# A change to a kernel

A Trainium2 kernel in raw Bass. Each change is traced through the code before it is run; then its result is given, and at the end why.

## The inputs

From the reference program:

~~~python
kernel_name = 'mk_lm_tower_d1_tok_ids1024_r4_fee1c9'
_drawn_inputs = setup_inputs
def setup_inputs(seed: int=0):
    np.random.seed(seed)
    _w = jnp.asarray
    def _rec_inputs():
        import jax
        import jax.numpy as jnp
        _rk = jax.random.key(seed)
        x = jax.random.randint(jax.random.fold_in(_rk, 1), (8, 256), 0, 31993, jnp.int32)
        return x
    x = _rec_inputs()
    def _L0_tok_setup():
        import jax, jax.numpy as jnp
        import numpy as np
        VOCAB_SIZE = 8000
        EMBED_DIM = 256
        def _trunc_normal(key, shape, lo=-3.0, hi=3.0):
            return jax.random.truncated_normal(key, lo, hi, shape, dtype=jnp.float32)
        key = jax.random.key(seed)
        k_x, k_w = jax.random.split(key)
        x = jax.random.randint(k_x, (4, 512), 0, VOCAB_SIZE, dtype=jnp.int64 if jax.config.read('jax_enable_x64') else jnp.int32)
        embeddings = _trunc_normal(k_w, (VOCAB_SIZE, EMBED_DIM))
        return {'x': x, 'embeddings': embeddings}
    _L0_tok_all = _L0_tok_setup()
    _L0_tok_in = {k: v for k, v in _L0_tok_all.items() if k in ('embeddings',)}
    del _L0_tok_all
    def _L0_attn_setup():
        import jax, jax.numpy as jnp
        import numpy as np
        N_HEADS = 16
        def _rotate_half(t):
            shp = t.shape
            t2 = t.reshape(*shp[:-1], shp[-1] // 2, 2)
            return jnp.stack((-t2[..., 1], t2[..., 0]), axis=-1).reshape(shp)
        key = jax.random.key(seed)
        k1, k2, k3 = jax.random.split(key, 3)
        B, N, D = (2, 512, 256)
        x = jax.random.normal(k1, (B, N, D), dtype=jnp.float32)
        w_qkv = jax.random.normal(k2, (D, 3 * D), dtype=jnp.float32) * D ** (-0.5)
        w_proj = jax.random.normal(k3, (D, D), dtype=jnp.float32) * D ** (-0.5)
        return {'x': x, 'w_qkv': w_qkv, 'w_proj': w_proj}
    _L0_attn_all = _L0_attn_setup()
    _L0_attn_in = {k: v for k, v in _L0_attn_all.items() if k in ('w_qkv', 'w_proj')}
    del _L0_attn_all
    def _L0_ffn_setup():
        import jax, jax.numpy as jnp
        import numpy as np
        B, S, H, E = (2, 2048, 256, 8)
        SCALE = 0.5
        key = jax.random.key(seed)
        k1, k2 = jax.random.split(key)
        x = jax.random.normal(k1, (B, S, H), dtype=jnp.float32)
        gate_w = jax.random.normal(k2, (E, H), dtype=jnp.float32) * 0.02
        coeff = SCALE * (1.0 + 0.05 * jnp.arange(E, dtype=jnp.float32))
        expert_w = coeff[:, None, None] * jnp.eye(H, dtype=jnp.float32)
        return {'x': x, 'gate_w': gate_w, 'expert_w': expert_w}
    _L0_ffn_all = _L0_ffn_setup()
    _L0_ffn_in = {k: v for k, v in _L0_ffn_all.items() if k in ('gate_w', 'expert_w')}
    del _L0_ffn_all
    return {'x': x, 'L0_tok_embeddings': _L0_tok_in['embeddings'], 'L0_attn_w_qkv': _L0_attn_in['w_qkv'], 'L0_attn_w_proj': _L0_attn_in['w_proj'], 'L0_ffn_gate_w': _L0_ffn_in['gate_w'], 'L0_ffn_expert_w': _L0_ffn_in['expert_w']}
def setup_inputs(seed=0):
    import zlib
    import numpy as np
    out = dict(_drawn_inputs(seed))
    spreads = {}
    factors = {}
    for name, (base, spread) in spreads.items():
        noise = np.random.default_rng([zlib.crc32(name.encode()), seed]).standard_normal(out[name].shape)
        drawn = base * np.exp(spread * noise) if base else spread * noise
        out[name] = jnp.asarray(drawn.astype(out[name].dtype))
    for name, factor in factors.items():
        out[name] = (out[name] * factor).astype(out[name].dtype)
    return out
~~~

## The kernel

This version passes the check below. Parts that the changes do not touch are left out, as marked.

~~~python
from contextlib import ExitStack
import numpy as np
import concourse.bass as bass
from concourse import mybir
F32 = mybir.dt.float32
F32R = mybir.dt.float32r
I32 = mybir.dt.int32
U32 = mybir.dt.uint32
ALU = mybir.AluOpType
ACT = mybir.ActivationFunctionType
AX = mybir.AxisListType
P = 128
# ... lines 13 to 15 left out
N_EXP = 8
STACKS = 3
VALS = 3
ROUTED = 6
BLOCKS = ROUTED * 2 + N_EXP - 1
PAIRS = (BLOCKS + 1) // 2
REGION = (ROUTED * 2 + 1) * P
NOWHERE = 1 << 30
def rope_tables(n, hd):
# ... lines 25 to 29 left out
    both = np.stack([cos, sin], axis=1).astype(np.float32)
    return np.ascontiguousarray(both.reshape(n // P, P, 2, hd).transpose(1, 0, 2, 3))
def position_tables(n_rows):
# ... lines 33 to 35 left out
    flat = [e, e * REGION - 1, np.arange(ROUTED * 2) * P, (e[None, :] <= e[:, None]).reshape(-1), j,
            (j[:, None] * P + e[None, :] * REGION).reshape(-1), e * n_rows]
    flat = np.concatenate(flat)[None, :].repeat(P, 0)
    return np.ascontiguousarray(np.concatenate([flat, p + 1, p + P * np.arange(ROUTED * 2)[None, :]], 1).astype(np.float32))
def tower(nc, x, emb, w_qkv, w_proj, gate_w, expert_w, rope, ramp, out):
    NB, N, _ = out.shape
    V, D = emb.shape
    HD = rope.shape[3]
    NH = D // HD
    NT = N // P
    C = D // P
    GROUPS = NH // 4
    SCALE = float(HD) ** -0.5
    KS = 3 * HD
    KM = KS + 2
    assert NT == 2 and C == 2 and NH == 16 and HD == 16 and NB % 2 == 0
    with ExitStack() as ctx:
# ... lines 53 to 56 left out
        def sem(name):
            return ctx.enter_context(nc.semaphore(name))
        rope_sb = sb("rope_sb", [P, NT, 2, HD])
        tables = sb("tables", [P, ramp.shape[1]])
        at = np.cumsum([0, N_EXP, N_EXP, ROUTED * NT, N_EXP * N_EXP, BLOCKS, BLOCKS * N_EXP, N_EXP, 1, ROUTED * NT])
        ramp_sb, tab_start, tab_full, tab_lower, tab_block, tab_row, tab_column, tab_next, tab_ids = [
            tables[:, int(a):int(z)] for a, z in zip(at, at[1:])]
# ... lines 64 to 76 left out
        ids = sb("ids", [P, NB * NT], I32)
        h0 = sb("h0", [P, NB * NT, D])
# ... lines 79 to 85 left out
        ROW = 2 * D + 4
        with ExitStack() as late:
            def over(name, shape, dt=F32):
                return late.enter_context(nc.sbuf_tensor(name, shape, dt))
            blank = over("blank", [P, ROW])
            blank_at = over("blank_at", [P, N_EXP], U32)
            n_rows = over("n_rows", [P, N_EXP])
            fuller = over("fuller", [P, N_EXP, ROUTED * NT])
# ... lines 94 to 107 left out
            block_column = over("block_column", [P, BLOCKS], I32)
            result = [over(f"result{i}", [P, 2, D]) for i in range(2)]
            res = over("res", [P, NT, D])
        rope_a = sb("rope_a", [P, NT, 2 * NH, HD])
        rope_b = sb("rope_b", [P, NT, 2 * NH, HD])
        qk = sb("qk", [P, NT, 4, HD, 8])
        parts = sb("parts", [P, 2, 4, N], F32R)
        Q_LOW, Q_HIGH, K_HIGH, K_LOW = range(4)
        with nc.sbuf_tensor("ew_raw", [P, C, N_EXP * D], F32) as ew_raw:
            pass
        late_stacks = sb("late_stacks", [P, 8, 2, N], F32R)
        stacks = [sb(f"stacks{i}", [P, 8, 2, N], F32R) for i in range(2)] + [late_stacks]
        vals = [sb(f"vals{i}", [P, NT, NH, STRIP]) for i in range(VALS)]
        block_high = [stacks[0][:, 2 * i, :, :].rearrange("p j n -> p (j n)") for i in range(2)]
        block_low = [stacks[0][:, 2 * i + 1, :, :].rearrange("p j n -> p (j n)") for i in range(2)]
        neg_max = sb("neg_max", [P, 2, NT, 8])
# ... lines 124 to 130 left out
        o_rs = sb("o_rs", [P, NT, NH])
        o_n = sb("o_n", [P, NT, NH, HD])
# ... lines 133 to 145 left out
        ends = [tab_start] + [sb(f"ends{b}", [P, N_EXP])[:, :] for b in range(ROUTED)]
        row_no = sb("row_no", [P, NT])
        row_at = sb("row_at", [P, ROUTED, NT], U32)
# ... lines 149 to 156 left out
        wide_raw = ew_raw[:, :, :].rearrange("p c n -> p (c n)")
        fetched = [[wide_raw[:, (2 * i + j) * ROW:(2 * i + j + 1) * ROW] for j in range(2)] for i in range(3)]
        sorted_rows = nc.dram_tensor("sorted_rows", [N_EXP * REGION, ROW], F32, kind="Internal").ap()
# ... lines 160 to 169 left out
        ids_in, rope_in, wp_in, ew_in, gw_in = map(sem, "ids_in rope_in wp_in ew_in gw_in".split())
        wqkv_in = [sem(f"wqkv_in{c}") for c in range(C)]
        gathered = [sem(f"gathered{b}") for b in range(NB)]
        h_zero, filled, pool_filled, ident_ok, identr_ok = map(sem, "h_zero filled pool_filled ident_ok identr_ok".split())
        wqkv_h_ok, wqkv_l_ok, wp_h_ok, wp_l_ok = map(sem, "wqkv_h_ok wqkv_l_ok wp_h_ok wp_l_ok".split())
        ew_h_ok, ew_l_ok, gw_h_ok, gw_l_ok = map(sem, "ew_h_ok ew_l_ok gw_h_ok gw_l_ok".split())
        f_stats, f_moments, f_var, f_rstd, f_normed = map(sem, "f_stats f_moments f_var f_rstd f_normed".split())
        xt_ps, xh_ok, xl_ok, v_ps, v_ok, qk_ps = map(sem, "xt_ps xh_ok xl_ok v_ps v_ok qk_ps".split())
        roped, rotated, qkt_ps, qkh_ok, qkl_ok, ones_ok = map(
            sem, "roped rotated qkt_ps qkh_ok qkl_ok ones_ok".split())
        ones_in = sem("ones_in")
        stack_in = sem("stack_in")
        s_ps, max_ok, mh_ok, ml_ok, mt_ps, mt_ok = map(sem, "s_ps max_ok mh_ok ml_ok mt_ps mt_ok".split())
        m_in = [sem("m_in0"), sem("m_in1")]
        t_ps, exp_ok, o_ps, o_ok = map(sem, "t_ps exp_ok o_ps o_ok".split())
        ot_ps, ors_ok, on_ok, ont_ps, oh_ok, ol_ok, proj_ps, h1_ok = map(
            sem, "ot_ps ors_ok on_ok ont_ps oh_ok ol_ok proj_ps h1_ok".split())
        g_stats, g_moments, g_var, g_rstd, g_normed, base_ok = map(
            sem, "g_stats g_moments g_var g_rstd g_normed base_ok".split())
        yt_ps, yh_ok, yl_ok, gate_ps, gate_ok, gatet_ps, score_ok, top_ok, at_ok, mask_ok = map(
            sem, "yt_ps yh_ok yl_ok gate_ps gate_ok gatet_ps score_ok top_ok at_ok mask_ok".split())
        exp_ps, acc_ok, res_ok, out_ok = map(sem, "expert_ps acc_ok res_ok out_ok".split())
        upper_ok, every_ok, blank_ok, row_ids_ok = map(sem, "upper_ok every_ok blank_ok row_ids_ok".split())
        place_ps, place_ok, placed_ok, ends_ok, row_no_ok, row_at_ok = map(
            sem, "place_ps place_ok placed_ok ends_ok row_no_ok row_at_ok".split())
        blank_at_ok, plan_ok, blanks_out = map(sem, "blank_at_ok plan_ok blanks_out".split())
        rows_out = [sem("rows_out0"), sem("rows_out1")]
        block_in = [sem(f"block_in{i}") for i in range(3)]
        bt_ps, bh_ok, bl_ok, block_ps, block_ok = map(sem, "bt_ps bh_ok bl_ok block_ps block_ok".split())
        routed_out = [sem("routed_out0"), sem("routed_out1")]
        SLOTS = 16
        VISITS = 8
        UNITS = 8
        FRONT = dict(stats=-8, norm=-6, x=-5, x_low=-4, qk0=-3, qk1=-1, rotate0=-2, rotate1=0, t0=1, low0=2, t1=3, low1=4, v=5)
        EARLY = dict(stats=-8, norm=-6, x=-5, x_low=-4, qk0=-3, qk1=-2, rotate0=-2, rotate1=-1, t0=0, low0=1, t1=1, low1=2, v=3)
        SECOND = dict(stats=-13, norm=-13, x=-12, x_low=-11, qk0=-10, qk1=-9, rotate0=-9, rotate1=-8, t0=-6, low0=-5, t1=-5,
# ... lines 206 to 211 stand in the diff
            return k < 4
        def front(k, what):
# ... lines 214 to 220 stand in the diff
            return 0 <= b + k < NB
        def steps(step):
            for b in range(-3, NB + 2):
                step(b, b % 2)
        def front_bank(k, t):
            return e_bank if early(k) and t == 1 else f_bank
        def first(b):
            return b == -2
        def second(b):
            return b == -1
        def score_pair(b, v):
            return t_pair if b == 0 and v % 2 else s_pair
        def maxima_slot(b):
            return 9 if b < 3 else 11
        def place(h):
            return 64 * (h % 2), h // 2
        def head(h):
            return 8 * (h % 2) + h // 2
        expert_banks = [e_bank, f_bank] + s_bank
        turn_bank = [f_bank, e_bank]
# ... lines 241 to 249 stand in the diff
        def fetches(m):
            return sum(16 * len(blocks_of(i)) for i in range(m % 3, m + 1, 3))
# ... lines 252 to 261 stand in the diff
            if value > 0:
                engine.wait_ge(semaphore, value)
        block = ctx.enter_context(nc.Block())
        @block.sync
        def _(sp):
            sp.sem_inc(out_ok, 16)
            sp.dma_start(ids[:, :], x).then_inc(ids_in, 16)
            for c in range(C):
                sp.dma_start(wqkv_raw[:, c, :], w_qkv[c * P:(c + 1) * P, :]).then_inc(wqkv_in[c], 16)
            sp.dma_start(rope_sb[:, :, :, :], rope).then_inc(rope_in, 16)
            sp.dma_start(tables[:, :], ramp).then_inc(rope_in, 16)
            sp.dma_start(gw_raw[:, :, :], gate_w).then_inc(gw_in, 16)
# ... lines 274 to 280 stand in the diff
                    r = 64 * half + KS
                    sp.dma_start(stacks[b % STACKS][r:r + 2, 4 * u:4 * u + 4, 0, :].bitcast(F32),
                                 max_rows[8 * half:8 * half + 8, u, :].bitcast(F32)).then_inc(m_in[u], 16)
            def restack(b):
                wait(sp, qkl_ok, b * NT + NT)
# ... lines 286 to 299 stand in the diff
                    sp.wait_ge(blanks_out, 16 * N_EXP)
                    for i in range(2):
                        sp.wait_ge(rows_out[i], 16 * NT * ROUTED // 2)
                if m >= 3:
                    sp.wait_ge(routed_out[(m - 3) % 2], sent(m - 3))
                for j in blocks_of(m):
                    row = sp.value_load(block_row[0:1, j:j + 1], min_val=0, max_val=N_EXP * REGION - P)
                    sp.dma_start(fetched[m % 3][j % 2], sorted_rows[bass.ds(row, P), :]).then_inc(block_in[m % 3], 16)
            def store(b):
# ... lines 309 to 319 stand in the diff
                    maximum(b + 1, 0)
# ... lines 321 to 326 stand in the diff
            def ones_rows(i):
# ... lines 328 to 334 stand in the diff
            for m in (PAIRS - 2, PAIRS - 1):
                sp.wait_ge(routed_out[m % 2], sent(m))
        @block.gpsimd
        def _(pool):
            g = nc.gpsimd
            pool.sem_inc(res_ok, 1)
# ... lines 341 to 355 left out
                                .broadcast_to([P, NT, ROW - 2 * D]), 0.0, None, ALU.add).then_inc(row_ids_ok, 1)
            def send_rows(b):
                wait(pool, row_at_ok, b + 1)
                wait(pool, row_ids_ok, b + 1)
                wait(pool, base_ok, b + 1)
                for t in range(NT):
# ... lines 362 to 373 stand in the diff
            def send_results(m):
                wait(pool, block_ok, m + 1)
                for j in blocks_of(m):
                    g.indirect_dma_start(out.rearrange("b n d -> (b n) d"),
                                         bass.IndirectOffsetOnAxis(ap=fetched[m % 3][j % 2][:, 2 * D:2 * D + 1].bitcast(U32), axis=0),
                                         result[m % 2][:, j % 2, :], None, bounds_check=NB * N - 1,
                                         oob_is_err=False).then_inc(routed_out[m % 2], 16)
            def gather(b):
                for j in range(b * NT, (b + 1) * NT):
                    pool.wait_ge(h_zero, b + 1)
                    g.indirect_dma_start(h0[:, j, :], None, emb, bass.IndirectOffsetOnAxis(ap=ids[:, j:j + 1], axis=0),
# ... lines 385 to 406 left out
            def finish(b):
                wait(pool, acc_ok, (b - ROUTED) * 16 + 17)
                wait(pool, out_ok, (b - ROUTED) * 16 + 16)
                g.tensor_tensor(res[:, :, :], acc[:, 0, :, :], acc[:, 1, :, :], ALU.add).then_inc(res_ok, 1)
            def expert_weights(ks):
                for k in ks:
                    pool.wait_ge(ew_h_ok, k + 1)
                    w = slice(k % 4 * 2 * D, (k % 4 + 1) * 2 * D)
                    g.tensor_tensor(ew_l[:, k // 4, w], ew_raw[:, k // 4, w], ew_h[:, k // 4, w].bitcast(F32),
                                    ALU.subtract).then_inc(ew_l_ok, 1)
# ... lines 417 to 420 left out
            def step(b, p):
                for s in range(SLOTS):
                    g_at = SLOTS * b + s
# ... lines 424 to 426 left out
                    for k in batches(front, "stats", g_at):
                        f_rs_of(k)
                    for k in batches(post, "stats", g_at):
                        g_rs_of(k)
                    for k in batches(post, "g_norm", g_at):
                        residuals(k)
                    for k in range(ROUTED):
                        if g_at == place_at(k):
                            number_rows(k)
                            send_rows(k)
                            if k == ROUTED - 1:
                                send_blanks()
# ... lines 439 to 445 stand in the diff
                    if s == 6 and b == -2:
                        gather(2)
                        gather(3)
                    if s == 6 and b in (-1, 0):
                        gather(2 * b + 6)
# ... lines 451 to 458 stand in the diff
            gather(1)
            steps(step)
        @block.tensor
        def _(pe):
            mm = nc.tensor.matmul
# ... lines 464 to 496 left out
            def qk_transpose(b, t):
# ... lines 498 to 501 left out
                else:
                    wait(pe, qkh_ok, b * NT + 1)
                    wait(pe, qkl_ok, b * NT + 1)
                wait(pe, rotated, b * NT + t + 1)
                for i in range(4):
# ... lines 507 to 522 stand in the diff
                wait(pe, ml_ok, b * 2 + u + 1)
                for t in range(NT):
                    m = tr(o_bank[0:16, N + t * P:N + (t + 1) * P].bitcast(F32R),
                           max_parts[:, u, t, :, :, :].rearrange("p i a j -> p (i a j)"), ident_r[:, :])
                m.then_inc(mt_ps, 1)
            def t_scores_wait(b, v, half):
                if v == 0 and b == 0:
# ... lines 530 to 536 stand in the diff
                    wait(pe, m_in[v // 4], b * 32 + 32)
                wait(pe, exp_ok, b * NH + 2 * v + half - 1)
            def t_scores_tile(b, v, half, c):
                r, pair = place(2 * v + half)
                m = mm(t_pair[:, half, c * N:(c + 1) * N], stacks[b % STACKS][r:r + KM, pair, 1, c * P:(c + 1) * P],
                       stacks[b % STACKS][r:r + KM, pair, 0, :], start=True, stop=True)
                if c == NT - 1:
                    m.then_inc(t_ps, 1)
            def visit(b, v):
# ... lines 546 to 553 stand in the diff
                        if here(b, 1):
                            scores_tile(b + 1, v, 1 - half, i)
            def outs_free(b, g):
                if g == 0:
                    wait(pe, mt_ok, b * 2 + 2)
                elif here(b, 1):
# ... lines 560 to 562 left out
            def outputs(b, g):
                wait(pe, exp_ok, b * NH + 4 * g + 4)
# ... lines 565 to 574 left out
            def o_transpose(b, t):
# ... lines 576 to 578 left out
                elif not last(b):
# ... lines 580 to 583 left out
            def on_transpose(b):
                wait(pe, on_ok, b * NT + NT)
                for c in range(C):
                    for t in range(NT):
                        k = (c * NT + t) * P
                        m = tr(m_bank[:, k:k + P],
                               o_n[:, t, c * NH // C:(c + 1) * NH // C, :].rearrange("p h d -> p (h d)"), ident[:, :])
# ... lines 591 to 604 left out
            def gate(b, p):
# ... lines 606 to 618 left out
            def experts(b, p, n):
                banks, k = expert_banks, b - ROUTED
                u, t = n // NT, n % NT
                if k == 0 and n == 0:
                    wait(pe, block_ok, PAIRS)
# ... lines 624 to 628 left out
            def count_places(b):
# ... lines 630 to 633 left out
                    wait(pe, qkl_ok, 4 * NT)
                wait(pe, row_at_ok, b)
                wait(pe, mask_ok, b * NT + NT)
                mm(e_bank[:, 0:N_EXP], upper[:, :], mask[:, p, 0, :], start=True, stop=True)
                mm(e_bank[:, N_EXP:2 * N_EXP], upper[:, :], mask[:, p, 1, :], start=True, stop=False)
                mm(e_bank[:, N_EXP:2 * N_EXP], every[:, :], mask[:, p, 0, :], start=False, stop=True)
# ... lines 640 to 646 stand in the diff
                    wait(pe, v_ok, NB)
                if m == 1:
                    wait(pe, row_at_ok, ROUTED)
                for j in blocks_of(m):
                    for c in range(C):
                        k = (j % 2 * C + c) * P
                        i = tr(turn_bank[m % 2][:, k:k + P], fetched[m % 3][j % 2][:, c * P:(c + 1) * P], ident[:, :])
                i.then_inc(bt_ps, 1)
# ... lines 655 to 665 stand in the diff
                                lambda c: ew_h[:, c, bass.ds(w, D)], lambda c: ew_l[:, c, bass.ds(w, D)])
                i.then_inc(block_ps, 1)
            def step(b, p):
                for s in range(SLOTS):
                    g_at = SLOTS * b + s
                    if s % 2 == 0:
                        visit(b, s // 2)
                    if here(b, 0) and s == 3:
                        max_transpose(b, 1)
                    if here(b, 1) and s == maxima_slot(b + 1):
                        max_transpose(b + 1, 0)
                    for k in batches(post, "o1", g_at):
                        if not last(k):
# ... lines 679 to 681 left out
                    for k in batches(post, "proj", g_at):
                        if last(k):
# ... lines 684 to 686 left out
                    for k in batches(post, "gate", g_at):
                        gate(k, k % 2)
                    for k in batches(post, "gate_t", g_at):
# ... lines 690 to 700 left out
                    if here(b, -1) and s == 1:
                        outputs(b - 1, 3)
                    if here(b, 0) and s in (5, 9, 13):
                        outputs(b, (s - 5) // 4)
                    for k in range(ROUTED):
                        if g_at == place_at(k):
                            count_places(k)
# ... lines 708 to 714 stand in the diff
                    for k in batches(post, "o0", g_at):
                        o_transpose(k, 0)
                        if last(k):
                            o_transpose(k, 1)
                    for k in batches(post, "proj", g_at):
                        if not last(k):
# ... lines 721 to 726 left out
        def _(act):
# ... lines 728 to 732 left out
            def values(b):
                wait(act, v_ps, b + 1)
                copy(vals[b % VALS][:, :, :, 0:HD], f_bank[:, :].rearrange("p (t h d) -> p t h d", t=NT, h=NH)).then_inc(v_ok, 1)
# ... lines 736 to 743 left out
            def exp(b, v):
                if v % 2 == 0:
                    wait(act, o_ps, b * GROUPS + v // 2 - 1)
                for half in range(2):
                    wait(act, t_ps, b * NH + 2 * v + half + 1)
                    nc.scalar.activation(probs[:, (2 * v + half) % RING, :, :].rearrange("p c n -> p (c n)"), t_pair[:, half, :],
# ... lines 750 to 761 left out
            def block_top(m):
                n = len(blocks_of(m)) * D
# ... lines 764 to 769 left out
            def expert_weights(k):
                if k == 0:
                    act.wait_ge(ew_in, 16)
                w = slice(k % 4 * 2 * D, (k % 4 + 1) * 2 * D)
                copy(ew_h[:, k // 4, w], ew_raw[:, k // 4, w]).then_inc(ew_h_ok, 1)
            def step(b, p):
                for s in range(SLOTS):
                    g_at = SLOTS * b + s
                    if here(b, 0) and s % 2 == 0:
                        exp(b, s // 2)
                    if here(b, 0) and s == 3:
                        max_row(b, 1)
                    if here(b, -1) and s == 1:
# ... lines 783 to 785 left out
                    if here(b, 0) and s in (6, 10, 14):
# ... lines 787 to 794 left out
                    if here(b, 1) and s == maxima_slot(b + 1):
                        max_row(b + 1, 0)
                    for k in batches(post, "y", g_at):
                        y_high(k, k % 2)
                    for k in batches(post, "gate", g_at):
                        gate_row(k)
# ... lines 801 to 808 stand in the diff
                        act.wait_ge(gw_in, 16)
                        copy(gw_parts[:, :, 0, :], gw_raw[:, :, :]).then_inc(gw_h_ok, 1)
            for c in range(C):
                act.wait_ge(wqkv_in[c], 16)
                copy(wqkv_h[:, c, :], wqkv_raw[:, c, :]).then_inc(wqkv_h_ok, 1)
            act.wait_ge(filled, VALS)
            steps(step)
        @block.vector
        def _(dve):
            v = nc.vector
            def norm_stats(b, src, st, mv, stats, moments):
                for t in range(NT):
                    v.bn_stats(st[:, t, :], src(t)).then_inc(stats, 1)
                for t in range(NT):
                    wait(dve, stats, b * NT + t + 1)
# ... lines 824 to 837 left out
            def rotate(b, t):
# ... lines 839 to 841 left out
                src = front_bank(b, t)[:, :].rearrange("p (h d) -> p h d", d=HD)
                cos = rope_sb[:, t, 0:1, :].broadcast_to([P, 2 * NH, HD])
                v.tensor_tensor(rope_a[:, t, :, :], src, cos, ALU.mult).then_inc(roped, 1)
                swap = front_bank(b, t)[:, :].rearrange("p (h i two) -> p h i two", two=2, i=HD // 2)[:, :, :, ::-1]
                sin = rope_sb[:, t, 1:2, :].broadcast_to([P, 2 * NH, HD]).rearrange("p h (i two) -> p h i two", two=2)
                v.tensor_tensor(rope_b[:, t, :, :].rearrange("p h (i two) -> p h i two", two=2), swap, sin,
                                ALU.mult).then_inc(roped, 1)
            def qk_low(b, t):
                wait(dve, qkh_ok, b * NT + t + 1)
                v.tensor_tensor(parts[:, :, Q_LOW:K_LOW + 1:K_LOW - Q_LOW, t * P:(t + 1) * P].rearrange("p i k n -> p k i n"),
                                front_bank(b, t)[:, :].rearrange("p (k i n) -> p k i n", k=2, i=2),
# ... lines 853 to 865 stand in the diff
                v.tensor_tensor(max_parts[:, u, :, :, 1, :], whole,
                                max_parts[:, u, :, :, 0, :].bitcast(F32), ALU.subtract).then_inc(ml_ok, 1)
            def o_norm(b, t):
                wait(dve, ot_ps, b * NT + t + 1)
                o = strips_bank(b, t)[:, :].rearrange("p (h s) -> p h s", s=STRIP)
                v.reciprocal(o_rs[:, t, :], o[:, :, HD]).then_inc(ors_ok, 1)
                wait(dve, ors_ok, b * NT + t + 1)
                v.tensor_tensor(o_n[:, t, :, :], o[:, :, 0:HD],
                                o_rs[:, t, :].rearrange("p (h o) -> p h o", o=1).broadcast_to([P, NH, HD]),
                                ALU.mult).then_inc(on_ok, 1)
            def o_low(b):
# ... lines 877 to 880 left out
            def residual(b):
# ... lines 882 to 896 left out
            def y_low(b, p):
# ... lines 898 to 901 left out
            def choose(b, p):
                wait(dve, gatet_ps, b + 1)
                both = m_bank[:, N:N + NT * 2 * N_EXP].rearrange("p (t a e) -> p t e a", t=NT, a=2)
                v.tensor_reduce(score[:, :, :], both, AX.X, ALU.add).then_inc(score_ok, 1)
# ... lines 906 to 914 left out
            def find_rows(b):
# ... lines 916 to 926 left out
                v.tensor_reduce(row_no[:, :], placed[:, :, :], AX.X, ALU.add).then_inc(row_no_ok, 1)
                wait(dve, row_no_ok, b + 1)
                v.tensor_copy(row_at[:, b, :], row_no[:, :]).then_inc(row_at_ok, 1)
            def plan_blocks():
# ... lines 931 to 935 left out
                wait(dve, ends_ok, ROUTED)
                v.tensor_scalar(blank_at[:, :], ends[ROUTED], tab_next, None, ALU.add).then_inc(blank_at_ok, 1)
                v.tensor_tensor(n_rows[:, :], ends[ROUTED], tab_start, ALU.subtract).then_inc(plan_ok, 1)
                dve.wait_ge(plan_ok, 1)
                v.tensor_tensor(fuller[:, :, :], per_expert(n_rows[:, :], ROUTED * NT),
                                tab_full.rearrange("p (o k) -> p o k", o=1).broadcast_to([P, N_EXP, ROUTED * NT]),
                                ALU.is_gt).then_inc(plan_ok, 1)
                dve.wait_ge(plan_ok, 2)
                v.tensor_reduce(n_blocks[:, :], fuller[:, :, :], AX.X, ALU.add).then_inc(plan_ok, 1)
                dve.wait_ge(plan_ok, 3)
                v.tensor_tensor(lower[:, :, :], tab_lower.rearrange("p (a e) -> p a e", e=N_EXP),
                                n_blocks[:, :].rearrange("p (o e) -> p o e", o=1).broadcast_to([P, N_EXP, N_EXP]),
                                ALU.mult).then_inc(plan_ok, 1)
                dve.wait_ge(plan_ok, 4)
                v.tensor_reduce(block_end[:, :], lower[:, :, :], AX.X, ALU.add).then_inc(plan_ok, 1)
                dve.wait_ge(plan_ok, 5)
                v.tensor_tensor(block_start[:, :], block_end[:, :], n_blocks[:, :], ALU.subtract).then_inc(plan_ok, 1)
                v.tensor_tensor(ended[:, :, :], per_block(block_end[:, :]), block_no, ALU.is_le).then_inc(plan_ok, 1)
                dve.wait_ge(plan_ok, 6)
                v.tensor_tensor(begun[:, :, :], per_block(block_start[:, :]), block_no, ALU.is_le).then_inc(plan_ok, 1)
                v.tensor_scalar(shift[:, :], block_start[:, :], -float(P), n_rows[:, 0:1], ALU.mult, ALU.subtract).then_inc(plan_ok, 1)
                dve.wait_ge(plan_ok, 8)
                v.tensor_tensor(owner[:, :, :], begun[:, :, :], ended[:, :, :], ALU.subtract).then_inc(plan_ok, 1)
                dve.wait_ge(plan_ok, 9)
                v.tensor_tensor(first_row[:, :, :], tab_row.rearrange("p (j e) -> p j e", e=N_EXP), per_block(shift[:, :]),
                                ALU.add).then_inc(plan_ok, 1)
                dve.wait_ge(plan_ok, 11)
                v.tensor_tensor(owned_row[:, :, :], first_row[:, :, :], owner[:, :, :], ALU.mult).then_inc(plan_ok, 1)
                v.tensor_tensor(owned_column[:, :, :], owner[:, :, :], per_block(tab_column), ALU.mult).then_inc(plan_ok, 1)
                dve.wait_ge(plan_ok, 12)
                v.tensor_reduce(row_sum[:, :], owned_row[:, :, :], AX.X, ALU.add).then_inc(plan_ok, 1)
                dve.wait_ge(plan_ok, 14)
                v.tensor_scalar(block_row[:, :], row_sum[:, :], n_rows[:, 0:1], None, ALU.add).then_inc(plan_ok, 1)
                v.tensor_reduce(column_sum[:, :], owned_column[:, :, :], AX.X, ALU.add).then_inc(plan_ok, 1)
                dve.wait_ge(plan_ok, 16)
                v.tensor_copy(block_column[:, :], column_sum[:, :]).then_inc(plan_ok, 1)
            def block_rest(m):
                n = len(blocks_of(m)) * D
# ... lines 974 to 977 left out
            def block_result(m):
                n = len(blocks_of(m))
# ... lines 980 to 982 left out
                both = wide_raw[:, 2 * (m % 3) * ROW:2 * (m % 3 + 1) * ROW].rearrange("p (j r) -> p j r", j=2)
                v.tensor_tensor(result[m % 2][:, 0:n, :], s_bank[m % 2][:, 0:n * D].rearrange("p (j d) -> p j d", d=D),
                                both[:, 0:n, D:2 * D], ALU.add).then_inc(block_ok, 1)
            def select(b, p, n):
                banks, k = expert_banks, b - ROUTED
# ... lines 988 to 1004 left out
            def weights_low(w_l, raw, w_h, done):
                v.tensor_tensor(w_l, raw, w_h.bitcast(F32), ALU.subtract).then_inc(done, 1)
# ... lines 1007 to 1013 left out
            def step(b, p):
                for s in range(SLOTS):
                    g_at = SLOTS * b + s
                    if here(b, 1) and s % 2:
                        maximum(b + 1, s // 2)
                        if s == 7:
                            max_split(b + 1, 0)
# ... lines 1021 to 1027 stand in the diff
                    if here(b, -2) and not routed(b - 2) and s > 0 and unit_in(b, s - 1) is not None:
                        select(b - 2, p, unit_in(b, s - 1))
                    for k in batches(front, "stats", g_at):
                        f_norm_a(k)
                        if k == 0:
                            qkv_weights_low()
# ... lines 1034 to 1043 left out
                        for k in batches(front, f"low{t}", g_at):
                            qk_low(k, t)
                    for t in range(NT):
                        for k in batches(post, f"norm{t}", g_at):
                            o_norm(k, t)
                    for k in batches(post, "o_low", g_at):
# ... lines 1050 to 1056 stand in the diff
                    for k in batches(post, "choose", g_at):
                        choose(k, k % 2)
                    for k in range(ROUTED):
                        if g_at == place_at(k):
                            find_rows(k)
                            if k == ROUTED - 1:
                                plan_blocks()
# ... lines 1064 to 1070 stand in the diff
                v.memset(h0[:, b * NT:(b + 1) * NT, :], 0.0).then_inc(h_zero, 1)
            v.memset(ones[:, :], 1.0).then_inc(ones_ok, 1)
            dve.wait_ge(ident_ok, 1)
            v.tensor_copy(ident_r[:, :], ident[:, :]).then_inc(identr_ok, 1)
            for i in range(VALS):
                v.memset(vals[i][:, :, :, HD:STRIP], 0.0).then_inc(h_zero, 1)
            dve.wait_ge(h_zero, NB + VALS)
            for i in range(VALS):
                v.memset(vals[i][:, :, :, HD:HD + 1], 1.0).then_inc(filled, 1)
            steps(step)
def kernel(x, L0_tok_embeddings, L0_attn_w_qkv, L0_attn_w_proj, L0_ffn_gate_w, L0_ffn_expert_w):
# ... lines 1082 to 1087 left out
    arrays = {
# ... lines 1089 to 1093 left out
        "expert_w": rows(np.asarray(L0_ffn_expert_w).transpose(2, 0, 1).reshape(d, -1)),
# ... lines 1095 to 1104 left out
~~~

## The check

Each version is built for the chip and then run in the instruction-level simulator with its race detector on. The run must end, and the outputs must be finite and agree with the reference within bounds. A version can fail by a data race, a semaphore race, a deadlock, NaN or inf, wrong values, a read of memory that it has not written, or a refusal by the build. The simulator fills memory that was never written with NaN and refuses most reads of bytes that still belong to an earlier tile.

## Change 1, to the kernel above

~~~diff
--- before.py
+++ after.py
@@ -206,6 +206,7 @@
                       low1=-4, v=-3)
         POST = dict(o0=2, o1=4, norm0=3, norm1=5, on=6, o_low=7, proj=8, residual=9, stats=10, g_norm=11,
                     y=12, y_low=13, gate=14, gate_t=15, choose=15)
+        QUICK = dict(POST, o_low=6, proj=7, residual=8, stats=8, g_norm=9, y=10, y_low=10, gate=11, gate_t=12, choose=12)
         LAST = dict(o0=2, o1=2, norm0=3, norm1=3, on=4, o_low=5, proj=6, residual=7, stats=7, g_norm=8,
                     y=9, y_low=10, gate=11, gate_t=12, choose=12)
         def early(k):
@@ -214,7 +215,7 @@
             table = SECOND if k == 1 else EARLY if early(k) else FRONT
             return SLOTS * (k - 2) + table[what]
         def post(k, what):
-            return SLOTS * (k + 1) + (LAST if last(k) else POST)[what]
+            return SLOTS * (k + 1) + (LAST if last(k) else QUICK if k == ROUTED - 1 else POST)[what]
         def batches(when, what, g):
             return [k for k in range(NB) if when(k, what) == g]
         def here(b, k):
@@ -241,9 +242,12 @@
         def routed(b):
             return b < ROUTED
         def place_at(b):
-            return SLOTS * (b + 2) + 2
+            return SLOTS * (b + 1) + 13 if b == ROUTED - 1 else SLOTS * (b + 2) + 2
+        TURNS = (5, 7, 9, 11, 13, 15, 16, 17, 18, 19, 20)
         def turn_at(m):
-            return SLOTS * (NB - 1) + 11 + m
+            return SLOTS * (NB - 1) + TURNS[m]
+        def product_at(m):
+            return turn_at(m + 1)
         PLAN = 17
         def blocks_of(m):
             return range(2 * m, min(2 * m + 2, BLOCKS))
@@ -252,10 +256,12 @@
         def sent(m):
             return sum(16 * len(blocks_of(i)) for i in range(m % 2, m + 1, 2))
         def unit_in(b, s):
-            slots = tuple(range(6, 14)) if b == NB else tuple(range(0, NH, 2))
+            slots = tuple(range(4, 12)) if b == NB else tuple(range(0, NH, 2))
             return slots.index(s) if s in slots else None
         def last(b):
             return b == NB - 1
+        def tight(b):
+            return b in (ROUTED - 1, NB - 1)
         def strips_bank(b, t):
             return t_bank[0] if last(b) and t == 1 else m_bank
         def wait(engine, semaphore, value):
@@ -274,7 +280,6 @@
             for b in range(2):
                 sp.wait_ge(gathered[b], 16 * NT)
             sp.dma_start(wp_raw, w_proj.rearrange("(c p) n -> p c n", p=P)).then_inc(wp_in, 16)
-            sp.dma_start(ew_raw[:, :, :], expert_w).then_inc(ew_in, 16)
             def maximum(b, u):
                 wait(sp, mt_ok, b * 2 + u + 1)
                 for half in range(2):
@@ -286,14 +291,19 @@
                 wait(sp, t_ps, (b - STACKS) * NH + NH)
                 for half in range(2):
                     r = 64 * half
-                    both = stacks[b % STACKS][r:r + HD, :, :, :].bitcast(F32)
+                    both = stacks[b % STACKS][r:r + KS:3, :, :, :].bitcast(F32)
                     sp.dma_start(both.rearrange("d j k n -> d j (k n)"),
                                  parts[:, half, Q_HIGH:K_HIGH + 1, :].bitcast(F32)).then_inc(stack_in, 16)
                     for i, (q_part, k_part) in enumerate(((Q_LOW, K_HIGH), (Q_HIGH, K_LOW))):
                         for k, part in enumerate((q_part, k_part)):
-                            at = r + (i + 1) * HD
-                            sp.dma_start(stacks[b % STACKS][at:at + HD, :, k, :].bitcast(F32),
+                            sp.dma_start(stacks[b % STACKS][r + i + 1:r + KS:3, :, k, :].bitcast(F32),
                                          parts[:, half, part, :].bitcast(F32)).then_inc(stack_in, 16)
+            def send_blanks():
+                sp.wait_ge(blank_ok, 2)
+                sp.wait_ge(blank_at_ok, 1)
+                for e in range(N_EXP // 2, N_EXP):
+                    row = sp.value_load(blank_at[0:1, e:e + 1], min_val=0, max_val=N_EXP * REGION - P)
+                    sp.dma_start(sorted_rows[bass.ds(row, P), :], blank[:, :]).then_inc(blanks_out, 16)
             def fetch(m):
                 if m == 0:
                     sp.wait_ge(plan_ok, PLAN)
@@ -309,11 +319,11 @@
                 wait(sp, res_ok, b - ROUTED + 2)
                 sp.dma_start(out[b].rearrange("(t p) d -> p t d", p=P), res[:, :, :]).then_inc(out_ok, 16)
             def step(b, p):
+                if b == NB - 2:
+                    wait(sp, t_ps, b * NH)
+                    sp.dma_start(ew_raw[:, :, :], expert_w).then_inc(ew_in, 16)
                 if here(b, 0):
                     maximum(b, 1)
-                if b == 0:
-                    sp.wait_ge(ew_l_ok, 8)
-                    ones_rows(2)
                 if here(b, 2):
                     restack(b + 2)
                 if here(b, 1):
@@ -321,6 +331,8 @@
                 if b == NB - 1:
                     for m in range(PAIRS):
                         fetch(m)
+                if b == NB - 2:
+                    send_blanks()
                 if here(b, -2) and not routed(b - 2):
                     store(b - 2)
             sp.wait_ge(ones_ok, 1)
@@ -328,7 +340,7 @@
                 for half in range(2):
                     r = 64 * half + KS
                     sp.dma_start(stacks[i][r:r + 2, :, 1, :].bitcast(F32), ones[:, :]).then_inc(ones_in, 16)
-            for i in range(2):
+            for i in range(STACKS):
                 ones_rows(i)
             steps(step)
             sp.wait_ge(out_ok, 16 * (NB - ROUTED + 1))
@@ -362,12 +374,13 @@
                     g.indirect_dma_start(sorted_rows, bass.IndirectOffsetOnAxis(ap=row_at[:, b, t:t + 1], axis=0),
                                          rows[b % 2][:, t, :], None, bounds_check=N_EXP * REGION - 1,
                                          oob_is_err=False).then_inc(rows_out[b % 2], 16)
-            def send_blanks():
+            def make_blank():
                 g.memset(blank[:, 0:2 * D], 0.0).then_inc(blank_ok, 1)
                 g.memset(blank[:, 2 * D:ROW].bitcast(I32), NOWHERE).then_inc(blank_ok, 1)
+            def send_blanks():
                 pool.wait_ge(blank_ok, 2)
                 pool.wait_ge(blank_at_ok, 1)
-                for e in range(N_EXP):
+                for e in range(N_EXP // 2):
                     g.indirect_dma_start(sorted_rows, bass.IndirectOffsetOnAxis(ap=blank_at[:, e:e + 1], axis=0),
                                          blank[:, :], None, bounds_check=N_EXP * REGION - 1,
                                          oob_is_err=False).then_inc(blanks_out, 16)
@@ -439,7 +452,7 @@
                     if s == 0 and here(b, -3) and not routed(b - 3):
                         finish(b - 3)
                     for m in range(PAIRS):
-                        if g_at == turn_at(m) + 1:
+                        if g_at == product_at(m):
                             send_results(m)
                     if s == 8 and b == -1:
                         upper_triangle()
@@ -451,8 +464,10 @@
                         gather(2 * b + 7)
                     if s == 6 and b == -1:
                         gate_weights()
-                    if s % 2 and b == -1:
-                        expert_weights([s // 2])
+                    if b == NB - 2 and s >= 8:
+                        expert_weights([s - 8])
+                    if b == NB - 2 and s == 0:
+                        make_blank()
                 if b == NB + 1:
                     finish(b - 2)
             gather(0)
@@ -507,16 +522,15 @@
                     m = tr(front_bank(b, t)[:, i * P:(i + 1) * P], qk[:, t, i, :, :].rearrange("p d j -> p (d j)"),
                            ident[:, :])
                 m.then_inc(qkt_ps, 1)
-            def scores_wait(b, v, half):
+            def scores_wait(b, v):
                 if v == 0:
                     wait(pe, stack_in, b * 160 + 160)
-                done = 2 * v - 2 if b == 0 else b * NH + 2 * v
-                wait(pe, max_ok, done - half)
+                wait(pe, max_ok, v - 1 if b == 0 else b * VISITS + v)
             def scores_tile(b, v, half, t):
                 r, pair = place(2 * v + half)
                 m = mm(score_pair(b, v)[:, half, t * N:(t + 1) * N], stacks[b % STACKS][r:r + KS, pair, 0, t * P:(t + 1) * P],
                        stacks[b % STACKS][r:r + KS, pair, 1, :], start=True, stop=True)
-                if t == NT - 1:
+                if half == 0 and t == NT - 1:
                     m.then_inc(s_ps, 1)
             def max_transpose(b, u):
                 wait(pe, o_ok, (b - 1) * GROUPS + (4 if u else 1 if maxima_slot(b) == 9 else 2))
@@ -530,7 +544,7 @@
                     pe.wait_ge(ones_in, 64)
                     pe.wait_ge(wp_l_ok, 1)
                     pe.wait_ge(gw_l_ok, 1)
-                    pe.wait_ge(max_ok, NH)
+                    pe.wait_ge(max_ok, VISITS)
                 if v == 0 and b == 2:
                     pe.wait_ge(ones_in, 96)
                 if v % 4 == 0:
@@ -546,8 +560,8 @@
                 for half in range(2):
                     if here(b, 0):
                         t_scores_wait(b, v, half)
-                    if here(b, 1):
-                        scores_wait(b + 1, v, 1 - half)
+                    if here(b, 1) and half == 0:
+                        scores_wait(b + 1, v)
                     for i in range(NT):
                         if here(b, 0):
                             t_scores_tile(b, v, half, i)
@@ -640,7 +654,12 @@
                 for t in range(NT):
                     m = mm(e_bank[:, 2 * N_EXP:3 * N_EXP], every[:, :], mask[:, p, t, :], start=(t == 0), stop=(t == NT - 1))
                 m.then_inc(place_ps, 1)
+            columns = {}
             def turn_blocks(m):
+                if m == 0:
+                    pe.wait_ge(plan_ok, PLAN)
+                for j in blocks_of(m):
+                    columns[j] = pe.value_load(block_column[0:1, j:j + 1], min_val=0, max_val=(N_EXP - 1) * D)
                 wait(pe, block_in[m % 3], fetches(m))
                 wait(pe, bl_ok, m - 1)
                 if m == 0:
@@ -655,11 +674,11 @@
             def block_products(m):
                 if m == 0:
                     pe.wait_ge(ew_l_ok, 8)
-                    wait(pe, max_ok, NB * NH)
+                    wait(pe, max_ok, NB * VISITS)
                 wait(pe, bl_ok, m + 1)
                 wait(pe, block_ok, m - 1)
                 for j in blocks_of(m):
-                    w = pe.value_load(block_column[0:1, j:j + 1], min_val=0, max_val=(N_EXP - 1) * D)
+                    w = columns.pop(j)
                     i = product(s_bank[m % 2][:, j % 2 * D:(j % 2 + 1) * D],
                                 lambda c: block_high[m % 2][:, (j % 2 * C + c) * P:(j % 2 * C + c + 1) * P],
                                 lambda c: block_low[m % 2][:, (j % 2 * C + c) * P:(j % 2 * C + c + 1) * P],
@@ -708,7 +727,8 @@
                     for m in range(PAIRS):
                         if g_at == turn_at(m):
                             turn_blocks(m)
-                        if g_at == turn_at(m) + 1:
+                    for m in range(PAIRS):
+                        if g_at == product_at(m):
                             block_products(m)
                     if here(b, -2) and not routed(b - 2) and unit_in(b, s) is not None:
                         experts(b - 2, p, unit_in(b, s))
@@ -801,8 +821,8 @@
                     for m in range(PAIRS):
                         if g_at == turn_at(m):
                             block_top(m)
-                    if second(b) and s % 2:
-                        expert_weights(s // 2)
+                    if b == NB - 2 and s >= 8:
+                        expert_weights(s - 8)
                     if first(b) and s == 4:
                         act.wait_ge(wp_in, 16)
                         copy(wp_h[:, :, :], wp_raw).then_inc(wp_h_ok, 1)
@@ -853,13 +873,12 @@
                                 parts[:, :, Q_HIGH:K_HIGH + 1, t * P:(t + 1) * P].rearrange("p i k n -> p k i n").bitcast(F32),
                                 ALU.subtract).then_inc(qkl_ok, 1)
             def maximum(b, k):
-                for half in (1, 0):
-                    wait(dve, s_ps, b * NH + 2 * k + 2 - half)
-                    v.tensor_reduce(neg_max[:, k // 4, :, 4 * half + k % 4],
-                                    score_pair(b, k)[:, half, :].rearrange("p (t n) -> p t n", t=NT), AX.X, ALU.max,
-                                    negate=True).then_inc(max_ok, 1)
+                wait(dve, s_ps, b * VISITS + k + 1)
+                v.tensor_reduce(neg_max[:, k // 4, :, :].rearrange("p t (i j) -> p i t j", i=2)[:, :, :, k % 4],
+                                score_pair(b, k)[:, :, :].rearrange("p i (t n) -> p i t n", t=NT), AX.X, ALU.max,
+                                negate=True).then_inc(max_ok, 1)
             def max_split(b, u):
-                wait(dve, max_ok, b * NH + 8 * u + 8)
+                wait(dve, max_ok, b * VISITS + 4 * u + 4)
                 whole = neg_max[:, u, :, :].rearrange("p t (i j) -> p t i j", i=2)
                 v.tensor_copy(max_parts[:, u, :, :, 0, :], whole).then_inc(mh_ok, 1)
                 wait(dve, mh_ok, b * 2 + u + 1)
@@ -1021,7 +1040,7 @@
                     if here(b, 0) and s == 0:
                         max_split(b, 1)
                     for k in batches(post, "stats", g_at):
-                        if not last(k):
+                        if not tight(k):
                             g_norm_a(k)
                     for k in batches(post, "g_norm", g_at):
                         g_norm_b(k)
@@ -1050,7 +1069,7 @@
                         o_low(k)
                     for k in batches(post, "residual", g_at):
                         residual(k)
-                        if last(k):
+                        if tight(k):
                             g_norm_a(k)
                     for k in batches(post, "y_low", g_at):
                         y_low(k, k % 2)
@@ -1064,7 +1083,7 @@
                     for m in range(PAIRS):
                         if g_at == turn_at(m):
                             block_rest(m)
-                        if g_at == turn_at(m) + 1:
+                        if g_at == product_at(m):
                             block_result(m)
             dve.sem_inc(acc_ok, 1)
             for b in range(NB):
~~~

### Trace

1. Hunks in the diff's order:
- Adds table `QUICK`; `post` gives it to batch 5. `place_at(5)` becomes 16·6+13 = 109. `TURNS`, `product_at`, `unit_in` and `tight` shift slots.
- SP: the `ew_raw` load moves from the start to step 6, behind `t_ps`. `restack` writes partitions with step 3. SP sends blanks 4..7. The step 0 block with `ew_l_ok` and `ones_rows(2)` goes, and all three `ones_rows` run before the steps.
- Pool: `make_blank` at step 6 slot 0, blanks 0..3, `expert_weights` at step 6 slots 8..15.
- PE: `s_ps` and `max_ok` count visits, not halves. `value_load` of the columns moves into `turn_blocks`.
- ACT: expert weights move to step 6. DVE: one `maximum` over two banks; `tight` norms; `product_at`.

2. Score counts. `visit` calls `scores_tile(b + 1, v, 1 - half, i)`, so half 1 is issued first and half 0 last. The increment sits on `half == 0 and t == NT - 1`, the last tile of the pair. MATMULs complete in program order, so `s_ps` = b·8+k+1 covers both banks. For batch 0 the pair alternates, and `v - 1` covers visit v-2: v=2 needs 1, v=7 needs 6. For b=1, v=0 needs 8, and v=7 needs 15, that is, visit 6 of batch 1 read. For b=7, v=7 needs 63. `max_split` wants b·8+4u+4. For b=0, u=0 that is 4, after k=3. These counts agree.

3. The new reduce. Input is [P, i=2, t=2, n=256]. Output `"p t (i j) -> p i t j"` sliced at k%4 is [P, 2, 2], at column 4i+k%4, the old `4 * half + k % 4`. VectorE may read PSUM. The shapes match.

4. Strided restack. KS = 48, so `r:r + 48:3` has 16 partitions, and `r+1` and `r+2` also have 16. Together they cover 0..47 once. Q and K parts keep their pairing inside each triple, so the contraction is the same sum. Rows 48 and 49 stay with maxima and ones. The partition step is in dim 0. Five DMAs per half, two halves, give 160, which agrees with `b * 160 + 160`.

5. Slots. BLOCKS = 19 and PAIRS = 10. `TURNS` has 11 entries, so `product_at(9)` reads index 10, slot 132, step 8 slot 4. `experts` unit 0 also starts at slot 4 of step 8. On PE the block products are written first in the slot; DVE `select` starts at s-1 = 4, thus s = 5. Nothing runs past the list.

6. Does the late `ew_raw` load hit live stack data? `ew_raw` is opened and closed just before `late_stacks`, both are 4096 floats per partition, so stack 2 takes those bytes. Stack 2 serves batches 2 and 5. The load waits `t_ps` ≥ 6·16 = 96, which is batch 5's last transposed score. Its scores came earlier on PE. Batches 6 and 7 use stacks 0 and 1. `wait(sp, t_ps, b * NH)` closes this.

7. Ones rows. `ones_rows` issues two DMAs per stack, each adding 16 to `ones_in`. Now `for i in range(STACKS): ones_rows(i)` issues six, up to 96, with no wait between. PE at b=0, v=0 still has `pe.wait_ge(ones_in, 64)` and then reads stack 0; the 96 is only waited for at b=2. Can stack 2's increments count toward 64? Stacks 1 and 2 alone give 64. The Trainium skill's DMA page says completion is not FIFO per issuing engine, and that two DMAs in flight on one semaphore can fill each other's count.

8. Was that already so? In the old code `ones_rows(2)` came in SP's step 0 after `maximum(b, 1)`. That waits `mt_ok` ≥ 2, whose transpose PE issues at slot 3, after visit (0,0) had passed the 64 wait. So at most 64 could be counted by then. The removed placement carried this order, and no other printed wait replaces it. The wait can be met by different increments.

9. Expert staging reads. `fetched[i][j]` is six slices of 516 floats in `wide_raw`, the same `ew_raw` bytes. `fetched[2]` covers floats 2064..3095. Pool piece 5 reads `ew_raw[:, 1, 512:1024]`, floats 2560..3071, and piece 6 starts at 3072. What orders the fetch after them? The diff deletes `sp.wait_ge(ew_l_ok, 8)`. `fetch(0)` waits `plan_ok`, `blanks_out` and `rows_out`; `fetch(2)` has no further wait because m < 3.

10. Pool sends its blanks at step 6 slot 13, inside the `place_at` loop, before `expert_weights([5])` of that slot; pieces 6 and 7 follow at slots 14 and 15. So `blanks_out` does not cover them. SP's `maximum(7, 1)` waits for `mt_ok` 16, which leads through PE, DVE and ACT's output work, but no printed line leads to Pool's pieces 5 and 6. PE waits `ew_l_ok` 8 in `block_products(0)`, which gates only later results; `fetch(2)` does not wait on those. This is a second fault, a write after read left unordered.

11. SP blanks. Both senders add 16 each, 4+4 = 8, and the only wait is for the total 128. `blank_at` on partition 0 is read behind `blank_at_ok`. `make_blank` at step 6 slot 0 provides `blank_ok`, and the plan comes from DVE at slot 13, which needs nothing from SP after `maximum(7, 0)`. No cycle appears. `blank` reuses `rope_a` bytes; batch 7's rotations are scheduled by slot 80, before slot 96, though the Pool lines reading them are left out.

12. Column registers. `turn_blocks(0)` waits `plan_ok` 17 before its loads, and `columns.pop(j)` follows each turn once. With at most two pairs live, four values are held. This closes.

13. Ranking. Two orders vanished with one removed block. The `ones_in` wait is met first, at the start of batch 0, and rests on structure, not timing. The `ew_raw` overwrite comes in step 7 and would be a data race. The forecast is that the semaphore race on `ones_in` stops this version first.

Verdict before the run: it fails with a semaphore race (chance of passing: 5 in 100).

### Result

The version failed with a semaphore race.

~~~text
SemaphoreRace: PE (I-1081) waits for semaphore $145 ones_in >= 64, which can be met by SP (I-63) (incremented it to 16), SP (I-64) (incremented it to 32), SP (I-65) (incremented it to 48), SP (I-66) (incremented it to 64) and also by SP (I-65) (incremented it to 48), SP (I-66) (incremented it to 64), SP (I-67) (incremented it to 80), SP (I-68) (incremented it to 96): on hardware the wait may pass after either.
~~~

## Trying a fix

Steps 7 and 8 found this: I-63 to I-66 likely serve stacks 0 and 1, and I-67 and I-68 stack 2, so only 96 is unambiguous. Steps 9 and 10 name the deleted `ew_l_ok` order; `fetch` needs it back, since `fetched[2]` even reaches piece 6.

~~~diff
--- before.py
+++ after.py
@@ -308,4 +308,5 @@
                 if m == 0:
                     sp.wait_ge(plan_ok, PLAN)
+                    sp.wait_ge(ew_l_ok, 8)
                     sp.wait_ge(blanks_out, 16 * N_EXP)
                     for i in range(2):
@@ -542,5 +543,5 @@
             def t_scores_wait(b, v, half):
                 if v == 0 and b == 0:
-                    pe.wait_ge(ones_in, 64)
+                    pe.wait_ge(ones_in, 96)
                     pe.wait_ge(wp_l_ok, 1)
                     pe.wait_ge(gw_l_ok, 1)
~~~

All six ones DMAs give 96, so no subset meets the first wait, and the batch 2 wait becomes redundant. SP issues them before its steps, so no cycle arises. `ew_l_ok` reaches 8 in step 6 on Pool, ahead of the PE turns that need the fetch, and orders every piece's read before it. The remaining risk is reuse of memory in left-out lines, which the earlier plan and late weight load may disturb. Chance of passing: 75 in 100.

The patched version stopped with an error in the simulator.

~~~text
RuntimeError: Attempt to update semaphore #199 blanks_out but it's being used by a software dma
~~~

### A second try, on top of the first

The `ones_in` message is gone; the first cause stands, and a fault that it hid now shows. Semaphore #199 `blanks_out` is held by a software DMA, yet something else updates it. In change 1, Pool's `send_blanks` adds 16 for each of blanks 0 to 3 through `g.indirect_dma_start`, while SP's new `send_blanks` adds 16 for each of blanks 4 to 7 through `sp.dma_start`, a hardware DMA. Step 11 checked only that the total is 128. The repair must give each sender its own semaphore, 4 times 16 = 64 each, and `fetch(0)` must wait for both, so that the split of the blanks stays. Of the other printed DMA semaphores, `gathered`, `rows_out` and `routed_out` are Pool's, and `block_in`, `ones_in`, `stack_in`, `m_in` and `ew_in` are SP's.

~~~diff
--- before.py
+++ after.py
@@ -193,5 +193,5 @@
         place_ps, place_ok, placed_ok, ends_ok, row_no_ok, row_at_ok = map(
             sem, "place_ps place_ok placed_ok ends_ok row_no_ok row_at_ok".split())
-        blank_at_ok, plan_ok, blanks_out = map(sem, "blank_at_ok plan_ok blanks_out".split())
+        blank_at_ok, plan_ok, blanks_out, sp_blanks_out = map(sem, "blank_at_ok plan_ok blanks_out sp_blanks_out".split())
         rows_out = [sem("rows_out0"), sem("rows_out1")]
         block_in = [sem(f"block_in{i}") for i in range(3)]
@@ -304,10 +304,11 @@
                 for e in range(N_EXP // 2, N_EXP):
                     row = sp.value_load(blank_at[0:1, e:e + 1], min_val=0, max_val=N_EXP * REGION - P)
-                    sp.dma_start(sorted_rows[bass.ds(row, P), :], blank[:, :]).then_inc(blanks_out, 16)
+                    sp.dma_start(sorted_rows[bass.ds(row, P), :], blank[:, :]).then_inc(sp_blanks_out, 16)
             def fetch(m):
                 if m == 0:
                     sp.wait_ge(plan_ok, PLAN)
                     sp.wait_ge(ew_l_ok, 8)
-                    sp.wait_ge(blanks_out, 16 * N_EXP)
+                    sp.wait_ge(blanks_out, 16 * (N_EXP // 2))
+                    sp.wait_ge(sp_blanks_out, 16 * (N_EXP - N_EXP // 2))
                     for i in range(2):
                         sp.wait_ge(rows_out[i], 16 * NT * ROUTED // 2)
~~~

Each semaphore now has one kind of sender, and `fetch(0)` waits for 64 on each, the full count of both, so neither wait can be met by a different set. One more semaphore should fit. What remains is a further hidden fault in the tail: the blanks written by two engines, the reuse of bank and tile memory at the earlier slots, or a left-out line that still expects the old slots. Chance of passing: 77 in 100.

The patched version passed the check.

The pass confirms the patches together; they were not run on a chip. They cure the semaphore race. The split of `blanks_out` answers the second message and keeps both senders. It adds no order: the old wait for 128 could be met only by all eight blanks, and the simulator refused the update, not the count. No run tested the `ew_l_ok` wait alone. `fetch(0)` now waits for all eight pieces, though it overwrites only 0 to 2; `fetch(2)` would do for pieces 5 and 6. PE's first transposed scores also wait for stack 2's ones; a semaphore per stack would avoid that.

## Why change 1 failed

An increment that a wait did not count is safe when it is ordered after the wait or after the increments that the wait counted. The message shows that stack 2's are neither, and the Trainium skill's DMA page agrees. Before the change, the `mt_ok` wait in `maximum(b, 1)` put them after the wait.

The fault of the second run has its rule in its own message: a semaphore that a software DMA is using takes no update from another kind of sender. Before the change, all eight blanks were sent by Pool.

A chip could let PE pass the `ones_in` wait after either set of increments. The DMAs are issued before `steps(step)`, three steps ahead of that wait; no run on a chip is shown.

The trace in hindsight. Steps 7 and 8 decided the first fault.

The overwrite of steps 9 and 10 was never reported: the first run stopped before it, and the second already had `sp.wait_ge(ew_l_ok, 8)`. Recounted, `fetched[2]` is floats 2064 to 3095 and meets pieces 4, 5 and 6. No printed line orders the reads of pieces 5 and 6 before `fetch(2)`, so a data race is likely, and the patched version keeps the wait.

Step 11 added the increments, 4 + 4 = 8, but did not ask who sends them. The second run showed that this mattered: the total was right, and the simulator refused SP's update. Its remark on the bytes of `rope_a` rests partly on left-out Pool lines; the pass brought no fault there.

To carry over. When DMAs are moved ahead of a wait on the semaphore they share, recount every increment that can be in flight at that wait; a threshold below that total does not say which transfers have landed, unless the increments left out are ordered after those that it counts. List the orders that the removed block's waits carried for later code too. When work is split between a software and a hardware DMA sender, give each its own semaphore.
